# A change to a kernel

A Trainium2 kernel in raw Bass. Each change is traced through the code before it is run; then its result is given, and at the end why.

## The inputs

From the reference program:

~~~python
kernel_name = 'mk_gnn_resnorm_d4_gnn_r16_1fafc5'
~~~

The reference program's inputs, by name, type and shape:

~~~text
x: float32 [3125, 96]
src: int32 [53125]
dst: int32 [53125]
edge_attr_32: float32 [53125, 32]
L1_gnn_W1_msg: float32 [96, 96]
L1_gnn_W1_edge: float32 [32, 96]
L1_gnn_W1_root: float32 [96, 96]
L1_gnn_b1: float32 [96]
L1_gnn_W2_msg: float32 [96, 96]
L1_gnn_W2_edge: float32 [32, 96]
L1_gnn_W2_root: float32 [96, 96]
L1_gnn_b2: float32 [96]
L3_gnn_W1: float32 [96, 96]
L3_gnn_b1: float32 [96]
L3_gnn_gn_weight: float32 [96]
L3_gnn_gn_bias: float32 [96]
L3_gnn_gn_mean_scale: float32 [96]
L3_gnn_W2: float32 [96, 96]
L3_gnn_b2: float32 [96]
~~~

## The kernel

This version passes the check below. Parts that the changes do not touch are left out, as marked.

~~~python
import concourse.bass as bass
from concourse import mybir
from contextlib import ExitStack, contextmanager
F32 = mybir.dt.float32
F16 = mybir.dt.float16
BF16 = mybir.dt.bfloat16
I32 = mybir.dt.int32
ALU = mybir.AluOpType
ACT = mybir.ActivationFunctionType
X_AXIS = mybir.AxisListType.X
N, F, DE, E = 3125, 96, 32, 53125
P = 125
T = N // P
C = E // P
SRC_MID = N // 2
# ... lines 16 to 20 left out
W = 25
S = P // W
NW = N // W
WK = -(-E // (NW * K))
WIN = WK * K
HOTW = T * W + 1
ATW = N + 3
BLK = 4
BANK = 512
G = 5
GE = G * P
HB = 5
# ... lines 33 to 36 left out
    def __call__(self, ins):
        self.n += 1
        ins.then_inc(self.sem, 1)
        self.eng.wait_ge(self.sem, self.n)
@contextmanager
def phase_semaphores(nc):
    made = []
    def sem(name):
        made.append(nc.alloc_semaphore(name=name))
        return made[-1]
    yield sem
    nc.clear_and_free_semaphores(made)
    nc.all_engine_barrier()
def build(nc, x, src, dst, src_cols, ea_t, w, out):
    top = ExitStack()
    with top:
        def keep(name, shape, dt):
            return top.enter_context(nc.sbuf_tensor(name, shape, dt))
        def sem(name):
            return top.enter_context(nc.semaphore(name))
        at = keep("counts", [P, T, ATW], F16)
        ident = keep("ident", [128, 128], F32)
        ident16 = keep("ident16", [P, P], F16)
        dinv = keep("dinv", [P, T], F32)
        dinv_lo = keep("dinv_lo", [P, T], F32)
        dsqrt = keep("dsqrt", [P, T], F32)
        has_in = keep("has_in", [P, T], F32)
        end_idx = keep("end_idx", [P, T], I32)
        start_f = keep("start_f", [1, T], F32)
        ev_d = nc.dram_tensor("edge_values", (E + WIN, 3), F32).ap()
# ... lines 67 to 73 stand in the diff
                   root_d=root_d, scan_d=scan_d, w=w)
        xs = keep("x_state", [P, T, F], F32)
        ctx["deg"] = keep("deg", [P, T], F32)
        ctx["x_loaded"] = x_loaded = sem("x_loaded")
        build_counts(ctx, src, dst, xs, x)
        degrees(ctx)
        with ExitStack() as st:
            hs = hop_state(ctx, st, "l0")
            hops(ctx, "l0", hs, xs, 1.0, 0.0, 0, 2, norm=xs)
        with ExitStack() as st:
            y1 = st.enter_context(nc.sbuf_tensor("y1", [P, T, 2 * F], F16))
            node_product(ctx, "c1w", xs, "W1_msg", "W1_root", "b1", y16=y1)
            edge_conv(ctx, "c1", src_cols, ea_t, "W1_edge", y1)
        with ExitStack() as st:
            y2 = st.enter_context(nc.sbuf_tensor("y2", [P, T, 2 * F], F16))
            with ExitStack() as s2:
                c1 = s2.enter_context(nc.sbuf_tensor("c1", [P, T, F], F32))
                conv_result(ctx, "c1r", c1, None)
                node_product(ctx, "c2w", c1, "W2_msg", "W2_root", "b2", y16=y2)
            edge_conv(ctx, "c2", src_cols, ea_t, "W2_edge", y2)
        with ExitStack() as st:
            c2 = st.enter_context(nc.sbuf_tensor("c2", [P, T, F], F32))
            conv_result(ctx, "c2r", c2, xs)
        with ExitStack() as st:
            hs = hop_state(ctx, st, "l2")
            h = hs["uf"]
            hops(ctx, "l2", hs, xs, 0.9, 0.1, 7, 2, norm=xs)
            node_product(ctx, "g1w", xs, "g_W1", hs=hs)
            hops(ctx, "g1", hs, h, 1.0, 0.0, 0, 1, bias="g_b1")
            node_product(ctx, "g2w", h, "g_W2", hs=hs, graph_norm=True)
            hops(ctx, "g2", hs, h, 1.0, 0.0, 0, 1, bias="g_b2", norm=xs, out=out)
def bc(ap, n):
    return ap.unsqueeze(2).to_broadcast([ap.shape[0], ap.shape[1], n])
def node_view(dram):
    return dram.rearrange("(t p) f -> p t f", p=P)
def build_counts(c, src, dst, xs, x):
    nc = c["nc"]
    with ExitStack() as st:
# ... lines 112 to 118 stand in the diff
            table_rounds(c, s1, s1.enter_context(phase_semaphores(nc)), tab)
def edge_values(c, st, src, dst, tab, xs, x):
    nc, sem, ident = c["nc"], c["sem"], c["ident"]
    def sb(name, shape, dt):
        return st.enter_context(nc.sbuf_tensor(name, shape, dt))
    di, si, pv = sb("di", [P, C], I32), sb("si", [P, C], I32), sb("pv", [P, 1], I32)
    ev = sb("ev", [P, C, 3], F32)
    dstf, srcf, pvf = sb("dstf", [P, C], F32), sb("srcf", [P, C], F32), sb("pvf", [P, 1], F32)
    tile16, sub16 = sb("tile16", [P, C], F16), sb("sub16", [P, C], F16)
    tmp, neq = sb("tmp", [P, C], F32), sb("neq", [P, C], F32)
    mask, src16 = sb("mask", [P, C], BF16), sb("src16", [P, C], F16)
    pidx, fidx = sb("pidx", [K, 1], F32), sb("fidx", [K, K], F32)
    i25 = sb("i25", [P, T], F16)
    flat = c["at"][:, :, :].rearrange("p t d -> p (t d)")
    hot_t = flat[:, 0:C * T].rearrange("p (c t) -> p c t", t=T)
    hot_s = flat[:, C * T + 1:C * (T + S) + 1].rearrange("p (c s) -> p c s", s=S)
    same = sb("same", [P, G, S], F32)
    part, pair = sb("part", [P, G], F32), sb("pair", [P, G, S], F32)
    blk, tl, bin_no = sb("blk", [P, 1], F32), sb("tl", [P, 1], F32), sb("bin_no", [P, S], F32)
    before = sb("before", [P, S, NW], F32)
    hist = sb("hist", [P, S], F32)
    pad = sb("pad", [K, 3 * WK], F32)
    count, most = sb("count", [1, NW], F32), sb("most", [1, 1], F32)
    ps = st.enter_context(nc.psum_tensor("hist_ps", [128, BANK], F32))
    ps2 = st.enter_context(nc.psum_tensor("start_ps", [128, BANK], F32))
    s_dst, s_src, s_prev, s_iota, s_ch = (sem(f"k_{n}") for n in ("dst", "src", "prev", "iota", "chain"))
    s_ev, s_mask, s_hot, s_hist, s_part, s_start, s_store = (
        sem(f"k_{n}") for n in ("ev", "mask", "hot", "hist", "part", "start", "store"))
    dst_v, src_v = (a.rearrange("(p c) -> p c", p=P) for a in (dst, src))
    ev_flat = c["ev_d"].rearrange("e a -> (e a)")
    with nc.Block() as block:
        @block.sync
        def _(sp):
            sp.dma_start(di[:, :], dst_v).then_inc(s_dst, 16)
            sp.dma_start(si[:, :], src_v).then_inc(s_src, 16)
            sp.dma_start(xs[:, :, :], node_view(x)).then_inc(c["x_loaded"], 16)
# ... lines 155 to 163 left out
        def _(act):
            act.wait_ge(s_iota, 1)
            with nc.allow_non_contiguous_dma(reason="the last dst of each partition, single values"):
# ... lines 167 to 169 left out
        def _(pool):
# ... lines 171 to 177 left out
            pool.iota(tab["iota"][:, :], pattern=[[1, HOTW]], base=0, channel_multiplier=0,
                      allow_small_or_imprecise_dtypes=True).then_inc(s_iota, 1)
            pool.iota(tab["wbase"][:, :], pattern=[[W, NW]], base=0, channel_multiplier=0,
                      allow_small_or_imprecise_dtypes=True).then_inc(s_iota, 1)
        @block.vector
        def _(v):
            ch = Chain(v, s_ch)
            def tile_of(out, a, size):
                ch(v.tensor_scalar(out, a, float(size // 2), 1.0 / size, ALU.subtract, ALU.mult))
                ch(v.tensor_scalar(out, out, MAGIC, MAGIC, ALU.add, ALU.subtract))
            v.memset(pad[:, :], -1.0)
            v.memset(tab["start"][:, NW:NW + 1], float(E))
# ... lines 190 to 192 left out
            ch(v.scalar_tensor_tensor(tl[:, :], blk[:, :], -float(T), pidx[0:P, :], ALU.mult, ALU.add))
            for b in range(G):
                v.tensor_scalar(same[:, b, :], blk[:, :].to_broadcast([P, S]), float(b), None, ALU.is_equal)
                v.tensor_scalar(bin_no[:, b:b + 1], tl[:, :], float(S), float(b), ALU.mult, ALU.add)
            ch(v.memset(part[:, :], 0.0))
            for b in range(S):
                v.tensor_scalar(before[:, b, :], fidx[0:P, 0:NW], bin_no[:, b:b + 1], None, ALU.is_gt)
            v.wait_ge(s_dst, 16)
            ch(v.tensor_copy(dstf[:, :], di[:, :]))
            tile_of(tmp[:, :], dstf[:, :], P)
            ch(v.tensor_copy(tile16[:, :], tmp[:, :]))
            v.tensor_tensor(hot_t[:, :, :], bc(tile16[:, :], T), i25[:, :].unsqueeze(1).to_broadcast([P, C, T]), ALU.is_equal)
            ch(v.scalar_tensor_tensor(tmp[:, :], tmp[:, :], -float(P), dstf[:, :], ALU.mult, ALU.add))
            tile_of(tmp[:, :], tmp[:, :], W)
            ch(v.tensor_copy(sub16[:, :], tmp[:, :]))
            v.tensor_tensor(hot_s[:, :, :], bc(sub16[:, :], S), i25[:, 0:S].unsqueeze(1).to_broadcast([P, C, S]),
                            ALU.is_equal).then_inc(s_hot, 1)
            v.wait_ge(s_src, 16)
            v.tensor_copy(ev[:, :, 2], dstf[:, :])
            ch(v.tensor_copy(srcf[:, :], si[:, :]))
            v.tensor_scalar(src16[:, :], srcf[:, :], float(SRC_MID), None, ALU.subtract)
            tile_of(tmp[:, :], srcf[:, :], P)
            v.scalar_tensor_tensor(ev[:, :, 1], tmp[:, :], -float(P), srcf[:, :], ALU.mult, ALU.add)
            v.scalar_tensor_tensor(ev[:, :, 0], tmp[:, :], float(W), dstf[:, :], ALU.mult, ALU.add).then_inc(s_ev, 1)
            v.wait_ge(s_hist, 1)
            ch(v.tensor_tensor(pair[:, :, :], ps[0:P, 0:G * S].rearrange("p (b s) -> p b s", s=S), same[:, :, :], ALU.mult))
            v.reduce_sum(hist[:, :], pair[:, :, :].rearrange("p b s -> p s b"), X_AXIS).then_inc(s_part, 1)
            v.wait_ge(s_start, 1)
            v.tensor_copy(tab["start_i"][:, :], ps2[0:1, 0:NW])
            ch(v.tensor_copy(tab["start"][:, 0:NW], ps2[0:1, 0:NW]))
            ch(v.tensor_tensor(count[:, :], tab["start"][:, 1:NW + 1], tab["start"][:, 0:NW], ALU.subtract))
# ... lines 224 to 233 stand in the diff
            v.tensor_tensor(neq[:, 1:C], dstf[:, 1:C], dstf[:, 0:C - 1], ALU.not_equal)
            ch(v.tensor_tensor(neq[:, 0:1], dstf[:, 0:1], pvf[:, :], ALU.not_equal))
            v.tensor_scalar(mask[:, :], neq[:, :], NEG, None, ALU.mult).then_inc(s_mask, 1)
        @block.tensor
        def _(pe):
            pe.wait_ge(s_hot, 1)
            for g in range(C // G):
                last = pe.matmul(ps[0:P, 0:G * S], hot_t[:, g * G:(g + 1) * G, :].rearrange("p c t -> p (c t)"),
                                 hot_s[:, g * G:(g + 1) * G, :].rearrange("p c s -> p (c s)"),
                                 start=(g == 0), stop=(g == C // G - 1))
            last.then_inc(s_hist, 1)
            pe.wait_ge(s_part, 1)
            for b in range(S):
                last = pe.matmul(ps2[0:1, 0:NW], hist[:, b:b + 1], before[:, b, :], start=(b == 0), stop=(b == S - 1))
            last.then_inc(s_start, 1)
def table_rounds(c, st, sem, tab):
    nc, at, iota, wbase, start_i = c["nc"], c["at"], tab["iota"], tab["wbase"], tab["start_i"]
    def sb(name, shape, dt):
        return st.enter_context(nc.sbuf_tensor(name, shape, dt))
    hot = sb("hot", [K, S, WK, HOTW], F16)
    low = sb("low_hot", [K, S, WK, 128], F16)
    win = sb("win", [K, NW, WK, 3], F32)
    key, lkey = sb("key", [K, S, WK], F32), sb("low_key", [K, S, WK], F32)
    key_n, far, out_by = (sb(n, [K, S, WK], F32) for n in ("key_next", "far", "out_by"))
    ones = sb("deg_ones", [P, 2], F16)
    ps = st.enter_context(nc.psum_tensor("count_ps", [128, 3, 2, BANK], F32))
    ps_deg = st.enter_context(nc.psum_tensor("deg_ps", [128, BANK], F32))
    s_gate, s_step, s_key, s_low, s_hot, s_bank, s_flush, s_one, s_deg = (
        sem(f"t_{n}") for n in ("gate", "step", "key", "low", "hot", "bank", "flush", "one", "deg"))
    s_win = [sem(f"t_win{q}") for q in range(S)]
    slot = [q % 3 for q in range(S)]
    ago = [2, 2, 3, 3, 3]
    FIRST = BLK * P
    POOL_WINDOW = 2
    STEPS = 5
    def pieces(w_slot):
        for b, (lo, hi) in enumerate(((0, FIRST // W), (FIRST // W, T))):
            yield slice(lo, hi), ps[0:P, w_slot, b, 0:(hi - lo) * W].rearrange("p (h d) -> p h d", d=W)
    def products(pe, w_slot, lows, hots):
        for k in range(WK):
            for b, (lo, hi) in enumerate(((0, FIRST), (FIRST, T * W))):
# ... lines 275 to 280 stand in the diff
        yield (lambda: v.tensor_tensor(k_out, edges[0], base, ALU.subtract),
               lambda: v.tensor_tensor(tmp, edges[2], base, ALU.subtract))
        yield (lambda: v.tensor_scalar(l_out, tmp, float(W - 1), None, ALU.subtract),)
        yield (lambda: v.scalar_tensor_tensor(tmp, tmp, -1.0, l_out, ALU.mult, ALU.max),)
        yield (lambda: v.tensor_scalar(tmp, tmp, 0.0, 1.0, ALU.max, ALU.min),)
        yield (lambda: v.scalar_tensor_tensor(l_out, tmp, 128.0, edges[1], ALU.mult, ALU.add),)
    with nc.Block() as block:
        def load(eng, q, n):
            first = eng.value_load(start_i[0:1, bass.ds(n, 1)], min_val=0, max_val=E)
            eng.dma_start(win[:, bass.ds(n, 1), :, :].rearrange("p o k a -> p (o k a)"),
                          edges_from(first)).then_inc(s_win[q], 16)
        def load_next(eng, q, t):
            eng.wait_ge(s_win[q], 16 * t)
            eng.sem_inc(s_gate, 1)
            load(eng, q, t * S + q)
        @block.sync
        def _(sp):
            mine = [q for q in range(S) if q != POOL_WINDOW]
            for q in mine:
                load(sp, q, q)
            with sp.Fori(1, T) as t:
                for q in mine:
                    load_next(sp, q, t)
        @block.gpsimd
        def _(pool):
            pool.sem_inc(s_bank, S)
            pool.sem_inc(s_flush, S)
            load(pool, POOL_WINDOW, POOL_WINDOW)
            def tile(t, more):
                if more:
                    load_next(pool, POOL_WINDOW, t + 1)
                for q in range(S):
                    pool.wait_ge(s_bank, S * t + q + 1)
                    pool.wait_ge(s_key, t + 1)
                    pool.tensor_tensor(low[:, q, :, :], iota[:, 0:128].unsqueeze(1).to_broadcast([K, WK, 128]),
                                       bc(lkey[:, q, :], 128), ALU.subtract).then_inc(s_low, 1)
            with pool.Fori(0, T - 1) as t:
                tile(t, True)
            tile(T - 1, False)
# ... lines 320 to 325 stand in the diff
            def step(now, n):
                for make in now:
                    last = make()
                last.then_inc(s_step, 1)
                return n
            def tile(t, more):
                v.wait_ge(s_step, STEPS * t + STEPS)
                v.wait_ge(s_low, S * t + 1)
                v.wait_ge(s_hot, S * t + 1)
                v.tensor_copy(lkey[:, :, :], out_by[:, :, :])
                v.tensor_copy(key[:, :, :], key_n[:, :, :]).then_inc(s_key, 1)
                v.wait_ge(s_key, t + 1)
                nxt = steps_of(t + 1) if more else None
                for q in range(S):
                    v.wait_ge(s_bank, S * t + q + 1)
                    for k in range(WK):
                        last = v.tensor_scalar(hot[:, q, k, :], iota[:, :], key[:, q, k:k + 1], None, ALU.is_equal)
                    v.wait_ge(s_low, S * t + q + 2)
                    v.tensor_scalar(low[:, q, :, :], low[:, q, :, :], 0.0, None, ALU.is_equal).then_inc(s_hot, 1)
                    if more:
                        if q == 0:
                            for r in range(S):
                                v.wait_ge(s_win[r], 16 * t + 32)
                        v.wait_ge(s_step, STEPS * (t + 1) + q)
                        step(next(nxt), None)
            v.sem_inc(s_low, 1)
            v.sem_inc(s_hot, 1)
            for r in range(S):
                v.wait_ge(s_win[r], 16)
            for i, now in enumerate(steps_of(0)):
                if i:
                    v.wait_ge(s_step, i)
                step(now, None)
            with v.Fori(0, T - 1) as t:
                tile(t, True)
# ... lines 361 to 372 stand in the diff
                for q in range(S):
                    n = t * S + q
                    act.wait_ge(s_bank, n + (S + 1))
                    for i, (tiles, counts) in enumerate(pieces(slot[q])):
                        last = act.copy(at[:, tiles, bass.ds(n * W, W)], counts)
                    last.then_inc(s_flush, 1)
    s_round, s_load, s_do, s_hot2, s_bank2, s_added, s_whole = (
        sem(f"r_{n}") for n in ("round", "load", "do", "hot", "bank", "added", "whole"))
    further, start = tab["further"], tab["start"]
    def rounds_and_windows(eng, on_round, on_window):
        n_round = eng.value_load(further[0:1, 0:1], min_val=1, max_val=E // WIN)
        n_window = eng.value_load(further[0:1, 1:2], min_val=1, max_val=NW)
        with eng.Fori(0, n_round) as r:
            on_round(r)
            with eng.Fori(0, n_window) as n:
                on_window(n, r * NW + n)
    with nc.Block() as block:
        @block.sync
        def _(sp):
            def on_round(r):
                sp.wait_ge(s_round, 2 * r + 2)
                sp.sem_inc(s_gate, 1)
            def on_window(n, m):
                sp.wait_ge(s_added, m + 1)
                sp.sem_inc(s_gate, 1)
                first = sp.value_load(start_i[0:1, bass.ds(n, 1)], min_val=0, max_val=E)
                sp.dma_start(win[:, 0, :, :].rearrange("p k a -> p (k a)"), edges_from(first)).then_inc(s_load, 16)
# ... lines 400 to 406 stand in the diff
            def on_round(r):
                v.tensor_scalar(start[:, 0:NW], start[:, 0:NW], float(WIN), float(E), ALU.add, ALU.min).then_inc(s_round, 1)
                v.wait_ge(s_round, 2 * r + 1)
                v.tensor_copy(start_i[:, :], start[:, 0:NW]).then_inc(s_round, 1)
            def on_window(n, m):
                edges = [win[:, 0:1, :, a] for a in range(3)]
                base = bc(wbase[:, bass.ds(n, 1)], WK)
                v.wait_ge(s_load, 16 * m + 16)
                for i, now in enumerate(key_steps(v, edges, base, key[:, 0:1, :], lkey[:, 0:1, :], far[:, 0:1, :])):
                    for make in now:
                        last = make()
                    last.then_inc(s_do, 1)
                    v.wait_ge(s_do, m * STEPS + (i + 1))
                for k in range(WK):
                    v.tensor_scalar(low[:, 0, k, :], iota[:, 0:128], lkey[:, 0, k:k + 1], None, ALU.is_equal)
                    last = v.tensor_scalar(hot[:, 0, k, :], iota[:, :], key[:, 0, k:k + 1], None, ALU.is_equal)
                last.then_inc(s_hot2, 1)
                v.wait_ge(s_bank2, m + 1)
                for tiles, counts in pieces(0):
                    to = at[:, tiles, bass.ds(n * W, W)]
                    last = v.tensor_tensor(to, to, counts, ALU.add)
                last.then_inc(s_added, 1)
                v.wait_ge(s_added, m + 2)
            rounds_and_windows(v, on_round, on_window)
            v.sem_inc(s_whole, 1)
            v.wait_ge(s_deg, 1)
            v.tensor_copy(c["deg"][:, :], ps_deg[0:P, 0:T])
        @block.tensor
        def _(pe):
            def on_window(n, m):
# ... lines 437 to 449 stand in the diff
        def sb(name, shape, dt):
            return st.enter_context(nc.sbuf_tensor(name, shape, dt))
        deg = c["deg"]
        tri, pidx, fidx = sb("tri", [P, P], F32), sb("d_pidx", [P, 1], F32), sb("d_fidx", [P, P], F32)
        one_row = sb("one_row", [1, P], F32)
        loops, y, e, root = (sb(f"d_{n}", [P, T], F32) for n in ("loops", "y", "e", "root"))
        ps2 = st.enter_context(nc.psum_tensor("end_ps", [128, BANK], F32))
        s_tri, s_sq, s_ch, s_end, s_iota, s_root = (sem(f"d_{n}") for n in ("tri", "sq", "chain", "end", "iota", "root"))
        with nc.Block() as block:
            @block.gpsimd
            def _(pool):
                pool.iota(pidx[:, :], pattern=[[0, 1]], base=0, channel_multiplier=1,
                          allow_small_or_imprecise_dtypes=True).then_inc(s_iota, 1)
                pool.iota(fidx[:, :], pattern=[[1, P]], base=0, channel_multiplier=0,
                          allow_small_or_imprecise_dtypes=True).then_inc(s_iota, 1)
            @block.tensor
            def _(pe):
                pe.wait_ge(s_tri, 1)
                pe.matmul(ps2[0:P, 0:T], tri[:, :], deg[:, :], start=True, stop=False)
                pe.matmul(ps2[0:P, 0:T], one_row[:, :], c["start_f"][:, :], start=False, stop=True).then_inc(s_end, 1)
            @block.scalar
            def _(act):
                act.wait_ge(s_sq, 1)
                act.activation(root[:, :], loops[:, :], ACT.Sqrt).then_inc(s_root, 1)
            @block.vector
            def _(v):
                ch = Chain(v, s_ch)
                v.memset(one_row[:, :], 1.0)
                v.wait_ge(s_iota, 2)
                v.tensor_scalar(tri[:, :], fidx[:, :], pidx[:, :], None, ALU.is_ge).then_inc(s_tri, 1)
                v.tensor_scalar(c["has_in"][:, :], deg[:, :], 1.0, None, ALU.min)
                v.tensor_scalar(loops[:, :], deg[:, :], 1.0, None, ALU.add).then_inc(s_sq, 1)
                v.wait_ge(s_sq, 1)
                flat = at[:, :, :].rearrange("p t d -> p (t d)")
                for k in range(T):
                    a = flat[:, k * (ATW + P):k * (ATW + P) + P]
                    v.tensor_tensor(a, a, ident[0:P, 0:P], ALU.add)
                v.wait_ge(s_root, 1)
                ch(v.reciprocal(y[:, :], root[:, :]))
                ch(v.tensor_tensor(e[:, :], y[:, :], y[:, :], ALU.mult))
                ch(v.tensor_tensor(e[:, :], e[:, :], loops[:, :], ALU.mult))
                ch(v.tensor_scalar(e[:, :], e[:, :], -0.5, 1.5, ALU.mult, ALU.add))
                ch(v.tensor_tensor(c["dinv"][:, :], y[:, :], e[:, :], ALU.mult))
                v.tensor_scalar(c["dinv_lo"][:, :], c["dinv"][:, :], LO, None, ALU.mult)
                v.tensor_copy(c["ident16"][:, :], ident[0:P, 0:P])
                v.scalar_tensor_tensor(c["dsqrt"][:, :], loops[:, :], 1.0 / LO, c["dinv"][:, :], ALU.mult, ALU.mult)
# ... lines 496 to 500 left out
def hop_state(c, st, tag):
    nc = c["nc"]
    def sb(name, shape, dt):
        return st.enter_context(nc.sbuf_tensor(f"{tag}_{name}", shape, dt))
    wide = sb("wide", [P, N], F32)
# ... lines 506 to 508 left out
class RowNorm:
    def __init__(self, c, st, tag, xs, sq, n=G):
# ... lines 511 to 513 left out
        self.mean, self.var, self.y, self.e = (
            st.enter_context(nc.sbuf_tensor(f"{tag}_{k}", [P, n], F32)) for k in ("mean", "var", "y", "e"))
        self.s_mid, self.s_sq, self.s_var, self.s_root = (c["sem"](f"{tag}_{k}") for k in ("mid", "sq", "var", "root"))
        self.groups = 0
    def vector(self, v, ch, g, h):
# ... lines 519 to 521 left out
        ch(v.tensor_tensor(x, x, h, ALU.add))
        ch(v.reduce_sum(mean, x, X_AXIS))
        ch(v.tensor_scalar(mean, mean, 1.0 / F, None, ALU.mult))
# ... lines 525 to 527 left out
        v.tensor_scalar(var, var, 1.0 / F, EPS, ALU.mult, ALU.add).then_inc(self.s_var, 1)
# ... lines 529 to 531 left out
        return v.tensor_tensor(x, x, bc(y, F), ALU.mult)
# ... lines 533 to 537 left out
def newton(v, ch, y, e, d):
    ch(v.tensor_tensor(e, y, y, ALU.mult))
    ch(v.tensor_tensor(e, e, d, ALU.mult))
    ch(v.tensor_scalar(e, e, -0.5, 1.5, ALU.mult, ALU.add))
    ch(v.tensor_tensor(y, y, e, ALU.mult))
def hops(c, tag, h, x0, keep, teleport, pairs, tail, norm=None, bias=None, out=None):
    nc, sem, at = c["nc"], c["sem"], c["at"]
    u, uf, xa, clo, cf, cl = (h[n] for n in ("u", "uf", "xa", "clo", "cf", "cl"))
    NG = T // G
    with ExitStack() as st:
        ps = st.enter_context(nc.psum_tensor(f"{tag}_ps", [128, HB, BANK], F32))
        s_ch, s_pre, s_prehi, s_b = (sem(f"{tag}_{n}") for n in ("ch", "pre", "prehi", "b"))
# ... lines 550 to 553 left out
        def program(eng, one):
            if pairs:
                with eng.Fori(0, pairs) as i:
# ... lines 557 to 562 left out
        with nc.Block() as block:
# ... lines 564 to 567 left out
            def _(sp):
                if bias:
                    sp.dma_start(b_sb[:, :], row_vector(c, bias, P)).then_inc(s_b, 16)
                if out is not None:
                    for g in range(NG):
                        sp.wait_ge(s_out, g + 1)
                        sp.dma_start(node_view(out)[:, g * G:(g + 1) * G, :], norm[:, g * G:(g + 1) * G, :]).then_inc(s_stored, 16)
                    sp.wait_ge(s_stored, 16 * NG)
            @block.tensor
            def _(pe):
                def one(hop, t, n, last_hop):
                    pe.wait_ge(s_w, n)
                    for k in range(T):
                        if t == 0:
                            pe.wait_ge(s_u, n + k)
                        last = pe.matmul(ps[:, t % HB, 0:2 * F], at[:, k, t * P:t * P + 128], u[hop][:, k, :],
                                         start=(k == 0), stop=(k == T - 1))
                    last.then_inc(s_pe, 1)
# ... lines 586 to 605 left out
            def _(v):
                ch = Chain(v, s_ch)
                dinv = c["dinv"]
                ch(v.scalar_tensor_tensor(cf[:, :], dinv[:, :], LO * keep, dinv[:, :], ALU.mult, ALU.mult))
                ch(v.tensor_scalar(cl[:, :], cf[:, :], 1.0 / LO, None, ALU.mult))
                for g in range(NG):
                    gs = slice(g * G, (g + 1) * G)
                    v.tensor_tensor(uf[:, gs, :], x0[:, gs, :], bc(c["dinv_lo"][:, gs], F), ALU.mult).then_inc(s_pre, 1)
                for g in range(NG):
                    gs = slice(g * G, (g + 1) * G)
                    v.wait_ge(s_prehi, 2 * g + 1)
                    v.scalar_tensor_tensor(u[0][:, gs, F:2 * F], u[0][:, gs, 0:F], -LO, uf[:, gs, :],
                                           ALU.mult, ALU.add).then_inc(s_u, G)
# ... lines 619 to 621 left out
                def finish(g):
                    gs = slice(g * G, (g + 1) * G)
                    ch(v.tensor_tensor(uf[:, gs, :], uf[:, gs, :], bc(c["dsqrt"][:, gs], F), ALU.mult))
                    if bias:
                        ch(v.tensor_tensor(uf[:, gs, :], uf[:, gs, :], b_sb[:, :].unsqueeze(1).to_broadcast([P, G, F]), ALU.add))
                    if rn:
                        rn.vector(v, ch, g, uf[:, gs, :]).then_inc(s_out, 1)
                def one(hop, t, n, last_hop):
                    b = t % HB
                    v.wait_ge(s_clo, n)
                    v.scalar_tensor_tensor(uf[:, t, :], ps[0:P, b, 0:F], cf[:, t:t + 1], clo[:, b, :],
                                           ALU.mult, ALU.add).then_inc(s_w, 1)
                    v.wait_ge(s_w, n + HB)
                    v.tensor_tensor(uf[:, t, :], uf[:, t, :], xa[:, t, :], ALU.add).then_inc(s_uf, 1)
                    if not last_hop:
                        v.wait_ge(s_hi, n)
                        v.scalar_tensor_tensor(u[(hop + 1) % 2][:, t, F:2 * F], u[(hop + 1) % 2][:, t, 0:F], -LO,
                                               uf[:, t, :], ALU.mult, ALU.add).then_inc(s_u, 1)
# ... lines 640 to 643 left out
def node_product(c, tag, xs, w1, w2=None, bias=None, hs=None, graph_norm=False, y16=None):
# ... lines 645 to 648 left out
    batches = [range(i, min(i + per, T)) for i in range(0, T, per)]
    kk = F + 1 if w2 else F
    with ExitStack() as st:
        def sb(name, shape, dt=F32):
            return st.enter_context(nc.sbuf_tensor(f"{tag}_{name}", shape, dt))
        wc = sb("w", [kk, m])
        xt = sb("xt", [kk, N]) if w2 else hs["wide"][0:F, :]
        y = y16 if w2 else hs["uf"]
        root = sb("root", [P, T, F]) if w2 else None
        par = sb("par", [F, 3]) if graph_norm else None
        part = sb("part", [F, 2 * len(turns)]) if graph_norm else None
        col = sb("col", [F, 8]) if graph_norm else None
        junk = hs["u"][0] if graph_norm else None
        pt = st.enter_context(nc.psum_tensor(f"{tag}_pt", [128, 3, BANK], F32))
        py = st.enter_context(nc.psum_tensor(f"{tag}_py", [128, 4, BANK], F32))
        s_w, s_scaled, s_t, s_c, s_y, s_hi, s_o, s_st, s_ch, s_n, s_m = (
            sem(f"{tag}_{n}") for n in ("w", "scaled", "t", "c", "y", "hi", "o", "st", "ch", "n", "m"))
        n_w = 16 * (1 + 2 * bool(w2) + 3 * graph_norm)
        NT, NB = len(turns), len(batches)
        def of(r, width):
            b = r.start // per
            return py[0:P, b % 4, 0:len(r) * m].rearrange("p (t f) -> p t f", f=m)[:, :, width]
        with nc.Block() as block:
            @block.sync
            def _(sp):
                sp.dma_start(wc[0:F, 0:F], c["w"][w1]).then_inc(s_w, 16)
                if graph_norm:
                    with nc.allow_non_contiguous_dma(reason="vectors of F values, one to a partition"):
                        for i, name in enumerate(("gn_weight", "gn_bias", "gn_scale")):
                            sp.dma_start(par[:, i:i + 1], c["w"][name].rearrange("(f o) -> f o", o=1)).then_inc(s_w, 16)
# ... lines 679 to 691 stand in the diff
                    if i >= 3:
                        pe.wait_ge(s_c, i - 2)
                    for t in turns[i]:
                        last = pe.transpose(pt[0:F, i % 3, (t % BLK) * P:(t % BLK + 1) * P], xs[:, t, :], ident[0:P, 0:P])
                    last.then_inc(s_t, 1)
                for i in range(NT if graph_norm else 2):
                    turn(i)
                pe.wait_ge(s_w, n_w)
                if w2:
                    pe.wait_ge(s_scaled, 3)
                if graph_norm:
                    pe.wait_ge(s_n, NT + 1)
                done = NT if graph_norm else 2
                for b, r in enumerate(batches):
                    while done < NT and r.stop > (done - 1) * BLK:
                        turn(done)
                        done += 1
                    if not graph_norm:
                        pe.wait_ge(s_c, (r.stop - 1) // BLK + 1)
                    if b >= 4:
                        pe.wait_ge(s_o, b - 3)
                    for j, t in enumerate(r):
                        last = pe.matmul(py[0:P, b % 4, j * m:(j + 1) * m], xt[:, t * P:(t + 1) * P], wc[:, :],
                                         start=True, stop=True)
                    last.then_inc(s_y, 1)
            @block.scalar
            def _(act):
                def copy(i):
                    r = turns[i]
                    act.wait_ge(s_t, i + 1)
# ... lines 722 to 752 left out
            def _(v):
                ch = Chain(v, s_ch)
                if w2:
                    v.wait_ge(s_w, n_w)
                    v.tensor_scalar(wc[0:F, 0:F], wc[0:F, 0:F], YS, None, ALU.mult).then_inc(s_scaled, 1)
                if graph_norm:
# ... lines 759 to 761 left out
                    v.scalar_tensor_tensor(col[:, 0:1], col[:, 1:2], -1.0 / N, par[:, 2:3], ALU.mult, ALU.mult).then_inc(s_m, 1)
# ... lines 763 to 765 left out
                    ch(v.tensor_scalar(col[:, 1:2], col[:, 1:2], 1.0 / N, EPS, ALU.mult, ALU.add))
# ... lines 767 to 770 left out
                    ch(v.tensor_tensor(col[:, 4:5], col[:, 3:4], par[:, 0:1], ALU.mult))
                    v.scalar_tensor_tensor(col[:, 5:6], col[:, 0:1], col[:, 4:5], par[:, 1:2], ALU.mult, ALU.add).then_inc(s_m, 1)
                for b, r in enumerate(batches):
                    if w2:
                        v.wait_ge(s_hi, b + 1)
                        v.tensor_tensor(y[:, r.start:r.stop, F:m], of(r, slice(0, F)), y[:, r.start:r.stop, 0:F], ALU.subtract)
                        v.tensor_copy(root[:, r.start:r.stop, :], of(r, slice(F, m))).then_inc(s_o, 1)
# ... lines 778 to 780 left out
def edge_conv(c, tag, src_cols, ea_t, w_edge, y):
# ... lines 782 to 790 left out
    with ExitStack() as st:
        sem = st.enter_context(phase_semaphores(nc))
        def sb(name, shape, dt):
            return st.enter_context(nc.sbuf_tensor(f"{tag}_{name}", shape, dt))
        gat = sb("gathered", [P, (G - 1) * G + 1, 2 * F], F16)
        idx_all = sb("idx_all", [P, C + G * G], I32)
        idx = sb("idx", [P, G, G], I32)
# ... lines 798 to 806 left out
        tr = st.enter_context(nc.psum_tensor(f"{tag}_tr", [128, 2, BANK], F32))
# ... lines 808 to 811 left out
        s_ea, s_mk, s_st = ([sem(f"{tag}_{n}{k}") for k in range(3)] for n in ("ea", "mk", "st"))
# ... lines 813 to 819 left out
        with nc.Block() as block:
            @block.sync
            def _(sp):
                sp.dma_start(idx_all[:, 0:C], src_cols).then_inc(s_w, 16)
                sp.dma_start(we[F:128, :], c["w"][w_edge]).then_inc(s_w, 16)
                with sp.Fori(0, n_it) as i:
                    sp.wait_ge(s_oh, i * T + 1)
                    sp.sem_inc(s_gate, 1)
                    sp.dma_start(srcs[:, :], c["src_d"][:, bass.ds(i * (G * GE) + HOT_G * GE, HE)].to_broadcast([P, HE])).then_inc(s_srcs, 16)
                    for q in range(G):
# ... lines 830 to 833 left out
                        sp.dma_start(comb[F:128, k, :], ea_t[:, bass.ds(n * GE, GE)]).then_inc(s_ea[k], 16)
                        sp.wait_ge(s_scan, n + (G + 1 - ago3[q]))
                        sp.sem_inc(s_gate, 1)
                        sp.dma_start(mk[:, k, :], c["mask_d"][:, bass.ds(n * GE, GE)].to_broadcast([F, GE])).then_inc(s_mk[k], 16)
            @block.gpsimd
            def _(pool):
# ... lines 840 to 843 left out
                for s in s_st:
# ... lines 845 to 847 left out
                with pool.Fori(0, n_it) as i:
                    for q in range(G):
# ... lines 850 to 853 left out
                        for j in gathered_by(q):
                            pool.indirect_dma_start(
                                out=gat[:, q * G + j if q < HOT_G else q * G, :], out_offset=None, in_=c["y_d"],
                                in_offset=bass.IndirectOffsetOnAxis(ap=idx[:, q, j:j + 1], axis=0),
                            ).then_inc(s_gat[q], 16)
            @block.tensor
            def _(pe):
                def messages(i, q):
# ... lines 862 to 869 left out
                    for j in gathered_by(q):
# ... lines 871 to 873 left out
                        last = pe.matmul(to, row[:, F:2 * F], ident16[:, :], start=False, stop=(j >= BLK - 1))
                    last.then_inc(s_msg, 1)
# ... lines 876 to 882 left out
                def turn_back(i, q):
# ... lines 884 to 886 left out
                    for j in range(G):
                        last = pe.transpose(tr[0:P, slot[q], j * F:(j + 1) * F], comb[0:F, slot3[q], j * P:(j + 1) * P],
                                            ident[0:F, 0:F])
                    last.then_inc(s_tr, 1)
                pe.wait_ge(s_w, 33)
                with pe.Fori(0, n_it) as i:
# ... lines 893 to 900 left out
            def _(v):
# ... lines 902 to 905 left out
                v.tensor_scalar(we[F:128, :], we[F:128, :], YS, None, ALU.mult).then_inc(s_w, 1)
# ... lines 907 to 914 left out
                with v.Fori(0, n_it) as i:
                    for q in range(G):
# ... lines 917 to 924 left out
                        v.tensor_tensor_scan(comb[0:F, k, 0:HE], mk[:, k, 0:HE], bank_a(q)[:, 0:HE],
                                             comb[0:F, slot3[(q - 1) % G], GE - 1:GE], ALU.add, ALU.max).then_inc(s_half, 1)
                        v.wait_ge(s_half, n + 1)
                        v.tensor_tensor_scan(comb[0:F, k, HE:GE], mk[:, k, HE:GE], msg[0:F, slot[q], 1, 0:P],
                                             comb[0:F, k, HE - 1:HE], ALU.add, ALU.max).then_inc(s_scan, 1)
                        v.tensor_copy(idx[:, q, :], idx_all[:, bass.ds((n + G) * G, G)]).then_inc(s_idx, 1)
            @block.scalar
            def _(act):
                with act.Fori(0, n_it) as i:
                    for q in range(G):
                        n = i * G + q
                        k = slot3[q]
                        act.wait_ge(s_st[k], 16 * nth_use(i, q) + 16)
                        act.wait_ge(s_tr, n + (G + 1))
                        act.activation(back[:, k, :], tr[0:P, slot[q], 0:G * F], ACT.Copy, scale=1.0 / YS).then_inc(s_back, 1)
                        act.wait_ge(s_back, n + (G + 1))
                        act.dma_start(scan_v[bass.ds(n, 1), :, :, :].rearrange("o p j f -> (o p) j f"),
                                      back[:, k, :].rearrange("p (j f) -> p j f", f=F)).then_inc(s_st[k], 16)
                for k in range(3):
                    act.wait_ge(s_st[k], 16 * uses[k] * n_it + 16)
def conv_result(c, tag, res, norm):
    nc, sem = c["nc"], c["sem"]
    with ExitStack() as st:
        root = st.enter_context(nc.sbuf_tensor(f"{tag}_root", [P, T, F], F32))
        s_g = [sem(f"{tag}_g{g}") for g in range(T // G)]
        s_r, s_ch = sem(f"{tag}_r"), sem(f"{tag}_ch")
        rn = None
        if norm is not None:
            sq = st.enter_context(nc.sbuf_tensor(f"{tag}_sq", [P, G, F], F32))
            rn = RowNorm(c, st, f"{tag}_n", norm, sq[:, :, :])
        with nc.Block() as block:
            @block.gpsimd
            def _(pool):
                for t in range(T):
                    pool.indirect_dma_start(out=res[:, t, :], out_offset=None, in_=c["scan_d"],
                                            in_offset=bass.IndirectOffsetOnAxis(ap=c["end_idx"][:, t:t + 1], axis=0),
# ... lines 961 to 967 stand in the diff
                    for g in range(T // G):
                        rn.scalar(act, g)
            @block.vector
            def _(v):
                ch = Chain(v, s_ch)
                v.wait_ge(s_r, 16)
                for g in range(T // G):
                    gs = slice(g * G, (g + 1) * G)
                    v.wait_ge(s_g[g], 16 * G)
                    ch(v.tensor_tensor(res[:, gs, :], res[:, gs, :], bc(c["has_in"][:, gs], F), ALU.mult))
                    ch(v.tensor_tensor(root[:, gs, :], root[:, gs, :], res[:, gs, :], ALU.add))
                    ch(v.scalar_tensor_tensor(res[:, gs, :], root[:, gs, :], 0.01, root[:, gs, :], ALU.mult, ALU.max))
                    if rn:
                        rn.vector(v, ch, g, res[:, gs, :])
_WEIGHTS = {"W1_msg": "L1_gnn_W1_msg", "W1_edge": "L1_gnn_W1_edge", "W1_root": "L1_gnn_W1_root", "b1": "L1_gnn_b1",
            "W2_msg": "L1_gnn_W2_msg", "W2_edge": "L1_gnn_W2_edge", "W2_root": "L1_gnn_W2_root", "b2": "L1_gnn_b2",
            "g_W1": "L3_gnn_W1", "g_b1": "L3_gnn_b1", "gn_weight": "L3_gnn_gn_weight", "gn_bias": "L3_gnn_gn_bias",
            "gn_scale": "L3_gnn_gn_mean_scale", "g_W2": "L3_gnn_W2", "g_b2": "L3_gnn_b2"}
def kernel(**inputs):
    import numpy as np
    import concourse.bacc as bacc
    from concourse.bass_utils import run_bass_kernel_spmd
    nc = bacc.Bacc("TRN2", target_bir_lowering=False, num_devices=1)
    src = np.asarray(inputs["src"])
    arrays = {
        "x": np.ascontiguousarray(inputs["x"]),
        "src": np.ascontiguousarray(src),
        "dst": np.ascontiguousarray(inputs["dst"]),
        "src_cols": np.ascontiguousarray(src.reshape(C, P).T),
# ... lines 997 to 1000 left out
    aps = {n: nc.dram_tensor("in_" + n, a.shape, mybir.dt.from_np(a.dtype), kind="ExternalInput").ap()
           for n, a in arrays.items()}
    out = nc.dram_tensor("out_x", (N, F), F32, kind="ExternalOutput").ap()
# ... lines 1004 to 1006 left out
~~~

## The check

Each version is built for the chip and then run in the instruction-level simulator with its race detector on. The run must end, and the outputs must be finite and agree with the reference within bounds. A version can fail by a data race, a semaphore race, a deadlock, NaN or inf, wrong values, a read of memory that it has not written, or a refusal by the build. The simulator fills memory that was never written with NaN and refuses most reads of bytes that still belong to an earlier tile. The race detector takes semaphore waits and drains, with what follows from them, as order. Queue order serves between TensorE's matmuls and transposes, except in the row-tile case below; on another engine it does not order a compute instruction's write after an earlier compute instruction's read, whatever the distance. It also counts as data races, when nothing orders them, two engines on one PSUM bank and 32-partition quadrant, reads included; two matmuls from different row tiles of one tiling mode into one bank and quadrant; and two Pool instructions in which different Q7 cores both read or both write the same 16 partitions, the cores being counted from each operand's start partition. A wait on an engine's compute instruction covers its earlier compute instructions. Most reads of SBUF or PSUM bytes last written under another tensor's name are refused, padding included.

## Change 1, to the kernel above

~~~diff
--- before.py
+++ after.py
@@ -67,7 +67,7 @@
         mask_d = nc.dram_tensor("segment_mask", (1, E), BF16).ap()
         src_d = nc.dram_tensor("sources", (1, E), F16).ap()
         y_d = nc.dram_tensor("messages", (N, 2 * F), F16).ap()
-        root_d = nc.dram_tensor("root_parked", (N, F), F32).ap()
+        root_d = nc.dram_tensor("root_parked", (P, T, F), F32).ap()
         scan_d = nc.dram_tensor("running_max", (E, F), F32).ap()
         ctx = dict(nc=nc, src_d=src_d, sem=sem, at=at, ident=ident, ident16=ident16, dinv=dinv, dinv_lo=dinv_lo, dsqrt=dsqrt, has_in=has_in,
                    end_idx=end_idx, start_f=start_f, ev_d=ev_d, mask_d=mask_d, y_d=y_d,
@@ -112,7 +112,7 @@
         def sb(name, shape, dt):
             return st.enter_context(nc.sbuf_tensor(name, shape, dt))
         tab = dict(iota=sb("iota", [K, HOTW], F16), wbase=sb("wbase", [K, NW], F32), start_i=sb("start_i", [1, NW], I32),
-                   start=sb("start", [1, NW + 1], F32), further=sb("further", [1, 2], I32))
+                   start=sb("start", [1, NW + 1], F32), further=sb("further", [1, 3], I32))
         with ExitStack() as s1:
             edge_values(c, s1, src, dst, tab, xs, x)
         with ExitStack() as s1:
@@ -224,10 +224,11 @@
             ch(v.reduce_max(most[:, :], count[:, :], X_AXIS))
             ch(v.tensor_scalar(most[:, :], most[:, :], 1.0 + (WIN - 1) / 2.0, 1.0 / WIN, ALU.subtract, ALU.mult))
             ch(v.tensor_scalar(most[:, :], most[:, :], MAGIC, MAGIC, ALU.add, ALU.subtract))
-            ch(v.tensor_scalar(count[:, 1:2], most[:, :], 1.0, float(NW - 1), ALU.min, ALU.mult))
-            ch(v.tensor_scalar(count[:, 1:2], count[:, 1:2], 1.0, None, ALU.add))
-            ch(v.tensor_scalar(count[:, 0:1], most[:, :], 1.0, None, ALU.max))
-            v.tensor_copy(tab["further"][:, :], count[:, 0:2])
+            v.tensor_scalar(count[:, 0:1], most[:, :], 1.0, None, ALU.max)
+            v.tensor_scalar(count[:, 1:2], most[:, :], 1.0, float(NW - 1), ALU.min, ALU.mult)
+            ch(v.tensor_scalar(count[:, 2:3], most[:, :], 1.0, float(T - 2), ALU.min, ALU.mult))
+            ch(v.tensor_scalar(count[:, 1:3], count[:, 1:3], 1.0, None, ALU.add))
+            v.tensor_copy(tab["further"][:, :], count[:, 0:3])
             v.tensor_copy(c["start_f"][:, :], ps2[0:1, 0:NW].rearrange("o (t s) -> o t s", s=S)[:, :, 0])
             v.wait_ge(s_prev, 16)
             ch(v.tensor_copy(pvf[:, :], pv[:, :]))
@@ -275,6 +276,11 @@
                 last = pe.matmul(ps[:, w_slot, b, 0:hi - lo], lows[:, k, :], hots[:, k, lo:hi],
                                  start=(k == 0), stop=(k == WK - 1))
         return last
+    def degrees_of(pe, t):
+        for k in range(T):
+            last = pe.matmul(ps_deg[:, bass.ds(t, 1)], at[:, k, bass.ds(t * P, 128)], ones[:, 0:1],
+                             start=(k == 0), stop=(k == T - 1))
+        return last
     def edges_from(first):
         return c["ev_d"][bass.ds(first, WIN), :].rearrange("(p k) a -> p (k a)", p=K)
     def key_steps(v, edges, base, k_out, l_out, tmp):
@@ -320,6 +326,7 @@
         @block.vector
         def _(v):
             v.memset(at[:, :, N:ATW], 0.0)
+            v.memset(ones[:, :], 1.0).then_inc(s_one, 1)
             def steps_of(t):
                 edges = [win[:, bass.ds(t * S, S), :, a] for a in range(3)]
                 return key_steps(v, edges, bc(wbase[:, bass.ds(t * S, S)], WK), key_n[:, :, :], out_by[:, :, :], far[:, :, :])
@@ -361,12 +368,15 @@
             tile(T - 1, False)
         @block.tensor
         def _(pe):
+            pe.wait_ge(s_one, 1)
             with pe.Fori(0, T) as t:
                 for q in range(S):
                     n = t * S + q
                     pe.wait_ge(s_flush, n + (S + 1 - ago[q]))
                     pe.wait_ge(s_hot, n + 2)
                     products(pe, slot[q], low[:, q, :, :], hot[:, q, :, :]).then_inc(s_bank, 1)
+                pe.wait_ge(s_flush, t * S + 2 * S)
+                degrees_of(pe, t)
         @block.scalar
         def _(act):
             with act.Fori(0, T) as t:
@@ -400,7 +410,6 @@
             rounds_and_windows(sp, on_round, on_window)
         @block.gpsimd
         def _(pool):
-            pool.memset(ones[:, :], 1.0).then_inc(s_one, 1)
             pool.sem_inc(s_added, 1)
         @block.vector
         def _(v):
@@ -437,13 +446,11 @@
                 pe.wait_ge(s_hot2, m + 1)
                 products(pe, 0, low[:, 0, :, :], hot[:, 0, :, :]).then_inc(s_bank2, 1)
             rounds_and_windows(pe, lambda r: None, on_window)
-            pe.wait_ge(s_one, 1)
+            n_tile = pe.value_load(further[0:1, 2:3], min_val=1, max_val=T - 1)
             pe.wait_ge(s_whole, 1)
-            for t in range(T):
-                for k in range(T):
-                    last = pe.matmul(ps_deg[:, t:t + 1], at[:, k, t * P:t * P + 128], ones[:, 0:1],
-                                     start=(k == 0), stop=(k == T - 1))
-            last.then_inc(s_deg, 1)
+            with pe.Fori(0, n_tile) as t:
+                degrees_of(pe, t)
+            degrees_of(pe, T - 1).then_inc(s_deg, 1)
 def degrees(c):
     nc, sem, at, ident = c["nc"], c["sem"], c["at"], c["ident"]
     with ExitStack() as st:
@@ -679,13 +686,13 @@
                 if w2:
                     sp.dma_start(wc[0:F, F:m], c["w"][w2]).then_inc(s_w, 16)
                     sp.dma_start(wc[F:kk, F:m], c["w"][bias].rearrange("(o f) -> o f", o=1)).then_inc(s_w, 16)
-                    yv, rv = node_view(c["y_d"]), node_view(c["root_d"])
+                    yv, rv = node_view(c["y_d"]), c["root_d"]
                     cuts = [0, 8, 16, 24, T]
                     for a, b in zip(cuts, cuts[1:]):
                         sp.wait_ge(s_o, -(-b // per))
                         sp.dma_start(yv[:, a:b, :], y[:, a:b, :]).then_inc(s_st, 16)
-                    sp.dma_start(rv, root[:, :, :]).then_inc(s_st, 16)
-                    sp.wait_ge(s_st, 16 * len(cuts))
+                        sp.dma_start(rv[:, a:b, :], root[:, a:b, :]).then_inc(s_st, 16)
+                    sp.wait_ge(s_st, 32 * (len(cuts) - 1))
             @block.tensor
             def _(pe):
                 def turn(i):
@@ -961,7 +968,7 @@
                                             ).then_inc(s_g[t // G], 16)
             @block.sync
             def _(sp):
-                sp.dma_start(root[:, :, :], node_view(c["root_d"])).then_inc(s_r, 16)
+                sp.dma_start(root[:, :, :], c["root_d"]).then_inc(s_r, 16)
             @block.scalar
             def _(act):
                 if rn:
~~~

### Trace

1. The hunks, in order.
 - `root_d` changes from `(N, F)` to `(P, T, F)` in DRAM.
 - `further` grows from `[1, 2]` to `[1, 3]`, 4 bytes more.
 - Vector fills `count[:, 0:3]` with fewer chain waits and copies three values.
 - `degrees_of(pe, t)` is new. It reads `at[:, k, t*P : t*P+128]` and `ones`, and writes `ps_deg[:, t]`.
 - `ones` is set by Vector in the first block, with `s_one`. The gpsimd memset goes.
 - In the first block TensorE waits `s_one`, then after each tile waits `s_flush` and calls `degrees_of(pe, t)`.
 - In the second block the full recount becomes `Fori(0, n_tile)` plus tile T-1.
 - `node_product` stores `root` in four cuts. The final `s_st` wait is `32 * (len(cuts) - 1)`.
 - `conv_result` loads `root` from the new layout.

2. Layout of `root_d`. The store side takes `rv = c["root_d"]`, sliced `rv[:, a:b, :]` against `root[:, a:b, :]`, both `[125, b-a, 96]`. The load side is `[125, 25, 96]` on both sides. Element (p, t, f) goes out and comes back under the same index. This closes.

3. Root stores and their semaphore. `sp.wait_ge(s_o, -(-b // per))` asks for every batch up to tile b. Vector increments `s_o` on `v.tensor_copy(root[...])`, which follows the write of the upper half of `y`. So `root[:, a:b]` is complete before its DMA. The cuts `[0, 8, 16, 24, 25]` give 4 pairs and 8 DMAs, 8 × 16 = 128. The wait is 32 × 4 = 128, so the count agrees and only the full total is awaited.

4. The `count` arithmetic. Are the three writes racing? All three read `most`, which was chained just before, and write columns 0, 1 and 2, which are disjoint. The earlier reader of `count`, `reduce_max`, was chained. The third write is chained and its wait covers the two earlier ones. The `+1.0` on `count[:, 1:3]` is chained before `tensor_copy`. With `most` = 0 the values are 1, 1, 1. With `most` >= 1 they are `most`, 125, 24. The bound `max_val=T - 1` is 24. Nothing is wrong here.

5. `ones` and its semaphore. Vector issues `memset(at[:, :, N:ATW])` and then `memset(ones).then_inc(s_one, 1)`. TensorE does `wait_ge(s_one, 1)` before its loop, which orders both memsets before it. The removed gpsimd memset goes together with the removed second wait, so `s_one` has one increment and one wait.

6. Flush counts. Pool seeds `s_flush` with S = 5. ScalarE adds one per window, so after tile t it stands at 5 + 5(t+1). The new wait is `t * S + 2 * S` = 5t + 10.
 - t = 0: 10, the seed plus five flushes.
 - t = 12: 70, which is 5 + 65.
 - t = 24: 130, which is 5 + 125.
 Is there a cycle? ScalarE needs `s_bank` at n + 6 for window n. Pool seeds 5 and TensorE has issued the products of all five windows before it waits. ScalarE therefore finishes without any later TensorE work. No deadlock.

7. Does ScalarE overwrite `at` under `degrees_of(t)`? The next tile's first copy goes to columns `n*W` with n = 5(t+1), which is column 125(t+1). It waits `s_bank` for window n, whose products are issued by TensorE after `degrees_of(t)`. The Trainium skill's TensorE page says matmuls start and complete in program order, and a wait on a later matmul covers the earlier ones. The copy comes after the read, so there is no write-after-read race.

8. What does `degrees_of(t)` read? The stationary slice is `bass.ds(t * P, 128)`, 128 columns, while tile t owns only 125.
 - t = 0: columns 0 to 127. Windows 0 to 4 fill columns 0 to 124. Columns 125, 126 and 127 belong to window 5, which by step 7 is copied only later.
 - t = 12: columns 1500 to 1627. Columns 1625 to 1627 are window 65, still to come.
 - t = 24: columns 3000 to 3127. Here 3125 to 3127 are the memset pad `N:ATW`, so this last trip is sound.
 For t = 0 to 23, three columns per k are read before the table copy that fills them.

9. Could an earlier writer have filled them? `edge_values` writes through `flat` of the same tensor: `hot_t` takes 0 to 425 × 25 = 10625, and `hot_s` takes 10626 to 12751. A row of `at` is 25 × 3128 = 78200 elements. Row k starts at 3128k, so k = 0 to 3 at columns 125 to 127 lie below 12751 and hold finite one-hot values. For k = 4 the elements are 12512 + 125 = 12637 to 12639, still inside. For k = 5 they are 15640 + 125 = 15765, beyond everything written. So k = 5 to 24 read bytes that no printed line has written. Lines 171 to 177 on Pool are left out, but no printed line there fills `at`, and the pad memset covers only `N:ATW`. In the old version the whole matrix was complete before these reads.

10. Where do those values go? Stationary column j produces output partition j, so partitions 125 to 127 of `ps_deg[:, 0]` take NaN. Partitions 0 to 124 use only written columns. `v.tensor_copy(c["deg"], ps_deg[0:P, 0:T])` reads just 125 partitions, so the numbers used downstream are unharmed. The instruction itself nevertheless takes NaN as operand and puts NaN into PSUM on the first trip, t = 0. The output is `ps_deg[:, ds(t, 1)]`, all 128 partitions, so those rows are really produced.

11. PSUM accumulation. Each column's group of 25 matmuls finishes before the next starts. `start=True` clears bits of the bank and not data, so finished columns stay. The second block overwrites column 0, or columns 0 to 23, and then column 24. `ps_deg` is its own bank beside the six of `count_ps`. Vector reads it only after `s_deg`. No collision.

12. Is the recount sufficient? With no further rounds the extra loop runs one round over window 0 only, inside tile 0, and n_tile = 1 recounts it. With further rounds 24 tiles plus the last are recounted. `s_whole` follows the last `at` add. Degrees are correct on partitions 0 to 124.

13. Weighing. Semaphores, layout and arithmetic all close. The one fault is the three-column overreach of step 8, which is met on every schedule in the first trip of the TensorE loop. It yields NaN in PSUM rows that nobody consumes, so a pass remains only if such an intermediate is tolerated. As the memory is simply NaN-filled, the likely first report is NaN on the way in that matmul, with the unwritten read as the other name for the same fault.

Verdict before the run: it produces NaN or inf (chance of passing: 30 in 100).

### Result

The version read memory that it had not written, or went out of bounds.

~~~text
RuntimeError: Attempt to read data for sbuf tensor counts (id: 6) accessed memory that's partially uninitialized
~~~

## Trying a fix

Steps 8 and 9 found this fault: "counts" is `at`, and its uninitialized part is columns 125 to 127 at k = 5, read by `bass.ds(t * P, 128)` at t = 0. Narrowing operand and output to P in `degrees_of` serves both callers; `hops` reads the finished matrix.

~~~diff
--- before.py
+++ after.py
@@ -279,5 +279,5 @@
     def degrees_of(pe, t):
         for k in range(T):
-            last = pe.matmul(ps_deg[:, bass.ds(t, 1)], at[:, k, bass.ds(t * P, 128)], ones[:, 0:1],
+            last = pe.matmul(ps_deg[0:P, bass.ds(t, 1)], at[:, k, bass.ds(t * P, P)], ones[:, 0:1],
                              start=(k == 0), stop=(k == T - 1))
         return last
~~~

With 125 stationary columns, trip t reads only windows 5t to 5t+4, all covered by the `s_flush` wait of 5t + 10. The output has 125 partitions, the same range Vector copies. `hist_ps` already uses a matmul of that width. The remaining risk is a second fault behind the early stop, in the recount loop over `n_tile` or the split root stores; their counts close at 24 tiles and 128. Chance of passing: 90 in 100.

The patched version passed the check.

The run confirms that the reads of `at` in `degrees_of` are defined once they stop at P columns; the patched version was not run on a chip. The patch cures the fault at the read, adds no wait, and gives up neither the overlap nor any other part of the change. The try's "columns 125 to 127 at k = 5" is too narrow: by the printed lines, k = 5 to 24 were unwritten there. The other hunks were not tested alone.

## Why change 1 failed

The rule comes from the message: a plain matmul's operand that is partly uninitialized is refused at the read, whatever becomes of the result. The kernel before the change read the same 128 columns only after the whole matrix was complete.

On a chip (not run) the code confines stale bytes to partitions 125 to 127 of `ps_deg`; Vector reads only `ps_deg[0:P, 0:T]`. Only the checker objects.

The trace in hindsight. The trace found the fault, but named the kind of failure wrongly. Steps 8 and 9 decided it; both recount correctly. Step 10 is false where it says the instruction "puts NaN into PSUM on the first trip": the read was refused before any such product was reported. Step 13 is false in "the likely first report is NaN on the way in that matmul": the report was an uninitialized read. Its "It yields NaN in PSUM rows that nobody consumes" is also false for this run, since the operand was refused before that matmul gave a result. Step 9 left the Pool lines 171 to 177 open; the message settles that they do not cover all the bytes read. The trace named no second fault, and the patched version showed none.

To carry over. When a read is moved from after a table is complete to the middle of filling it, compare the width of the read with the width already filled: here each 128-column slice reaches three columns past its 125-column tile.
